# A change to a kernel

A Trainium2 kernel in raw Bass. Each change is traced through the code before it is run; then its result is given, and at the end why.

## The inputs

From the reference program:

~~~python
kernel_name = 'mk_sandwich_d1_jaxref_r8_51b853'
_drawn_inputs = setup_inputs
def setup_inputs(seed: int=0):
    np.random.seed(seed)
    _w = jnp.asarray
    def _L0_attn_setup():
        import jax, jax.numpy as jnp
        import numpy as np
        import math
        D_MODEL = 128
        NUM_HEADS = 16
        D_HEAD = D_MODEL // NUM_HEADS
        BATCH = 4
        SEQ = 256
        def _trunc_normal(key, shape, sd):
            return sd * jax.random.truncated_normal(key, -3.0, 3.0, shape, dtype=jnp.float32)
        key = jax.random.key(seed)
        kx, kq, kk, kv, ko = jax.random.split(key, 5)
        sd = (2.0 / (NUM_HEADS * D_HEAD + D_MODEL)) ** 0.5
        x = jax.random.normal(kx, (BATCH, SEQ, D_MODEL), dtype=jnp.float32)
        WQ = _trunc_normal(kq, (NUM_HEADS, D_HEAD, D_MODEL), sd)
        WK = _trunc_normal(kk, (NUM_HEADS, D_HEAD, D_MODEL), sd)
        WV = _trunc_normal(kv, (NUM_HEADS, D_HEAD, D_MODEL), sd)
        WO = _trunc_normal(ko, (NUM_HEADS, D_MODEL, D_HEAD), sd)
        return {'x': x, 'WQ': WQ, 'WK': WK, 'WV': WV, 'WO': WO}
    _L0_attn_in = _L0_attn_setup()
    def _L0_ffn_setup():
        import jax, jax.numpy as jnp
        import numpy as np
        E, D, F = (8, 128, 512)
        B, S = (4, 256)
        def _layernorm(x, g, b, eps=1e-05):
            mu = jnp.mean(x, axis=-1, keepdims=True)
            var = jnp.var(x, axis=-1, keepdims=True)
            return (x - mu) * jax.lax.rsqrt(var + eps) * g + b
        key = jax.random.key(seed)
        ks = jax.random.split(key, 5)
        return {'input_features': jax.random.normal(ks[0], (B, S, D), jnp.float32), 'centroids': jax.random.normal(ks[1], (E, D), jnp.float32) * 0.1, 'ln_g': jnp.ones((E, D), jnp.float32), 'ln_b': jnp.zeros((E, D), jnp.float32), 'w1': jax.random.normal(ks[2], (E, F, D), jnp.float32) * (1.0 / np.sqrt(D).astype(np.float32)), 'b1': jnp.zeros((E, F), jnp.float32), 'w2': jax.random.normal(ks[3], (E, D, F), jnp.float32) * (1.0 / np.sqrt(F).astype(np.float32)), 'b2': jnp.zeros((E, D), jnp.float32)}
    _L0_ffn_in = _L0_ffn_setup()
    _d = {'L0_attn_x': _L0_attn_in['x'], 'L0_attn_WQ': _L0_attn_in['WQ'], 'L0_attn_WK': _L0_attn_in['WK'], 'L0_attn_WV': _L0_attn_in['WV'], 'L0_attn_WO': _L0_attn_in['WO'], 'L0_ffn_centroids': _L0_ffn_in['centroids'], 'L0_ffn_ln_g': _L0_ffn_in['ln_g'], 'L0_ffn_ln_b': _L0_ffn_in['ln_b'], 'L0_ffn_w1': _L0_ffn_in['w1'], 'L0_ffn_b1': _L0_ffn_in['b1'], 'L0_ffn_w2': _L0_ffn_in['w2'], 'L0_ffn_b2': _L0_ffn_in['b2']}
    _x0 = _d['L0_attn_x']
    _d['L0_attn_x'] = jax.random.normal(jax.random.fold_in(jax.random.key(seed), 1), (16, 256, 128), dtype=_x0.dtype)
    del _x0
    return _d
def setup_inputs(seed=0):
    import zlib
    import numpy as np
    out = dict(_drawn_inputs(seed))
    spreads = {'L0_ffn_ln_g': (1.0, 0.2),
     'L0_ffn_ln_b': (0.0, 0.368),
     'L0_ffn_b1': (0.0, 0.375),
     'L0_ffn_b2': (0.0, 0.271)}
    factors = {}
    for name, (base, spread) in spreads.items():
        noise = np.random.default_rng([zlib.crc32(name.encode()), seed]).standard_normal(out[name].shape)
        drawn = base * np.exp(spread * noise) if base else spread * noise
        out[name] = jnp.asarray(drawn.astype(out[name].dtype))
    for name, factor in factors.items():
        out[name] = (out[name] * factor).astype(out[name].dtype)
    return out
~~~

## The kernel

This version passes the check below. Parts that the changes do not touch are left out, as marked.

~~~python
from contextlib import ExitStack
import numpy as np
import concourse.bass as bass
from concourse import mybir
ALU = mybir.AluOpType
ACT = mybir.ActivationFunctionType
AX_X = mybir.AxisListType.X
F32 = mybir.dt.float32
BF16 = mybir.dt.bfloat16
I32 = mybir.dt.int32
U32 = mybir.dt.uint32
P = 128
EPS = 1e-5
NEG = -1e30
class Nth:
    def __init__(self, k, trip=None, unroll=1):
        self.k, self.trip, self.unroll = k, trip, unroll
    def plus(self, n):
        return Nth(self.k + n, self.trip, self.unroll)
    def times(self, a, b=0):
        return a * self.k + b if self.trip is None else self.trip * (self.unroll * a) + (a * self.k + b)
    def turns(self, ring, a, b=0):
        here = a * (self.k // ring) + b
        return here if self.trip is None else self.trip * (self.unroll // ring * a) + here
    def slot(self, ring):
        assert self.trip is None or self.unroll % ring == 0
        return self.k % ring
    def follows(self, n):
        return self.k >= n
    def pick(self, table, width=1, step=1, b=0):
        at = self.times(step, b)
        if self.trip is None:
            return table[:, at:at + width]
        return table[:, bass.ds(at, width)]
def sandwich_kernel(nc, x, attn_w, w1t, w2t, ln_cols, b1_cols, b2, cent_t, out):
    B, SEQ, D = x.shape
    NH = 16
    DH = D // NH
    E, _, F = w1t.shape
    NT = B * SEQ // P
    FC = F // P
    NG = NH // 4
    SCALE = float(DH) ** -0.5
    ST = NT + E
    ROW = D + 1
    SP1 = F + 2 + FC
    assert D == P and SEQ == 2 * P and B % 2 == 0
    RING = 3
    UB, UT = 3, 4
# ... lines 50 to 52 left out
    z_dram = nc.dram_tensor("z_rows", (NT * P + ST * P, D), F32, kind="Internal").ap()
    qk_dram = nc.dram_tensor("qk_parts", (RING, 2, 3, DH, NH, SEQ), BF16, kind="Internal").ap()
    sh_dram = nc.dram_tensor("shift_rows", (RING, 2, 2, 8 * SEQ), BF16, kind="Internal").ap()
    with ExitStack() as ctx:
# ... lines 57 to 62 left out
        wat = sb("wat", [P, 4, D])
        w1_tab = sb("w1_tab", [P, E, SP1])
        w2_tab = sb("w2_tab", [P, E * FC * D])
        b2_tab = sb("b2_tab", [P, E * D])
        cent = sb("cent", [P, E])
# ... lines 68 to 70 left out
        before = sb("before", [P, P], BF16)
        onesb = sb("onesb", [P, P], BF16)
        mhalf = sb("mhalf", [P, NT])
        x_all = sb("x_all", [P, NT, D])
        late = sb("late", [P, NT * (D + ROW)])
        f_all = late[:, 0:NT * D].rearrange("p (t d) -> p t d", d=D)
        pay = late[:, NT * D:].rearrange("p (t d) -> p t d", d=ROW)
        fill = late[:, 0:ST * ROW].rearrange("p (t d) -> p t d", d=ROW)
        mvx = sb("mvx", [P, NT, 2])
        vex = sb("vex", [P, NT])
        rsx = sb("rsx", [P, NT])
        stx = sb("stx", [P, NT, 6])
        xn = sb("xn", [P, RING, 2, D])
# ... lines 84 to 99 left out
        yb = sb("yb", [P, RING, 2, D])
        yn = sb("yn", [P, 2, D])
        fb = sb("fb", [P, 2, D])
# ... lines 103 to 107 left out
        aff = sb("aff", [P, NT, E])
# ... lines 109 to 112 left out
        down = sb("down", [P, E])
        steps = sb("steps", [P, NT])
        slots = sb("slots", [P, ST])
        ntile = sb("ntile", [P, 4, E])
        tstart = sb("tstart", [P, E])
# ... lines 118 to 123 left out
        def carve(table, *shapes):
            flat = table[:].rearrange("p a b c d -> p (a b c d)" if len(table.shape) == 5 else
                                      "p a b c -> p (a b c)" if len(table.shape) == 4 else "p a b -> p (a b)")
            at, views = 0, []
            for shape in shapes:
                n = int(np.prod(shape))
                view = flat[:, at:at + n]
# ... lines 131 to 135 left out
                at += n
            return views
        hot, base, cnt, above, over = carve(p0, (NT, E), (NT, E), (2, NT, E), (E, NT), (ST, E))
        (hot_words,) = carve(p1, (NT * E // 2,))
        hotb = hot_words.bitcast(BF16).rearrange("p (t e) -> p t e", e=E)
        xs, w1s, nT, hs = carve(vaug, (4, ROW), (2, SP1), (2, P), (2, FC, P))
        (zo,) = carve(oT, (4, D))
        ids = sb("ids", [P, 4], I32)
        z_all = aug[:, 0:2 * NT * D].bitcast(F32).rearrange("p (t d) -> p t d", d=D)
        mvz = sb("mvz", [P, NT, 2])
        stz = sb("stz", [P, NT, 6])
        vez = sb("vez", [P, NT])
        rsz = sb("rsz", [P, NT])
        nbz = sb("nbz", [P, NT])
        S = ps("S", [P, 2, 512])
        ST0 = ps("ST0", [P, 4, SEQ])
# ... lines 152 to 158 stand in the diff
                 "ln_st ln_ag ln_ve ln_rs yn_d x2_d f_d fc_d pay_d fT_r fT_d aff_r aff_d id_in "
                 "ex_d hot_d cnt_r rt pos_d scat w1_d id_d xsT_r nT_d h_r ha_d hd_d z_r zo_d "
                 "zf_d st_z agg_z ve_z rs_z nb_z zn_d out_w tl").split()
        s = {n: sem(n) for n in names}
        qk_w = [sem(f"qk_w{p}") for p in range(RING)]
# ... lines 164 to 171 left out
        LAST = B - 1
        def part(p, c):
            return qkp[:, p, c:6 - c:5 - 2 * c, :]
        def hidden(p, c):
            return S[:, p, c * P:(c + 1) * P] if c < FC // 2 else ST0[:, 2 * p:2 * p + 2].rearrange("p a n -> p (a n)")[
                :, (c - FC // 2) * P:(c - FC // 2 + 1) * P]
        def wait_fixed(eng, name, value):
            if not isinstance(value, int):
                value = eng.compute_val(value)
            eng.wait_ge(s["consts"], 1)
            eng.wait_ge(name, value)
        def iterations(eng, step):
            first = UB + 1
            trips = (B - 3 - first) // UB
            for i in range(first):
                step(Nth(i))
            with eng.Fori(0, trips) as trip:
                for k in range(UB):
                    step(Nth(first + k, trip, UB))
            for i in range(first + trips * UB, B + 3):
                step(Nth(i))
        def tiles(eng, step):
            for k in range(-2, UT):
                step(Nth(k))
            with eng.Fori(0, ST // UT - 2) as trip:
                for k in range(UT):
                    step(Nth(UT + k, trip, UT))
            for k in range(ST - UT, ST):
                step(Nth(k))
        def at(i, stage):
            b = i.plus(stage)
            return b if 0 <= b.k <= LAST else None
# ... lines 204 to 212 stand in the diff
                if b.follows(RING):
                    wait_fixed(sp, aug_in[p], b.turns(RING, 96))
                sp.dma_start(qk_dram[p].rearrange("s c d h t -> (d h) (s c) t"), qkp[:, p]).then_inc(qk_w[p], 16)
            def parts_in(b):
                p = b.slot(RING)
                wait_fixed(sp, qk_w[p], b.turns(RING, 16, 16))
                if b.follows(RING):
                    wait_fixed(sp, s["st1_r"], b.times(NG, -NG * (RING - 1)))
                row = 0
                for n in (3, 2, 1):
                    rows = n * DH
                    sp.dma_start(qaug[row:row + rows, p], qk_dram[p, 0, 0:n].rearrange("c d h t -> (c d) h t"))\
                        .then_inc(aug_in[p], 16)
                    sp.dma_start(kaug[row:row + rows, p], qk_dram[p, 1, 3 - n:3].rearrange("c d h t -> (c d) h t"))\
                        .then_inc(aug_in[p], 16)
                    row += rows
            def shift(b, half):
                p = b.slot(RING)
                wait_fixed(sp, s["sh_d"], b.times(2, half + 1))
                if b.follows(RING):
                    wait_fixed(sp, sh_in[half], b.times(16, -16 * (RING - 1)))
                sp.dma_start(sh_dram[p, half].rearrange("c (r t) -> (c r) t", t=P), nmT[:, p, half])\
                    .then_inc(sh_w[half], 16)
                wait_fixed(sp, sh_w[half], b.times(16, 16))
                if b.follows(RING):
                    wait_fixed(sp, s["st1_r"], b.times(NG, -NG * (RING - 1)))
                sp.dma_start(qaug[SHIFT:P, p, 8 * half:8 * half + 8],
                             sh_dram[p, half].rearrange("c (h t) -> c h t", t=SEQ)).then_inc(sh_in[half], 16)
            parts_out(Nth(0))
            sp.wait_ge(s["qzero"], 1)
            sp.wait_ge(s["kone"], 1)
            parts_in(Nth(0))
            parts_out(Nth(1))
            sp.wait_ge(s["qzero"], 3)
            sp.wait_ge(s["kone"], 3)
# ... lines 248 to 267 stand in the diff
                        .then_inc(s["w_ffn"], 16)
                if i.k == 1:
                    sp.wait_ge(s["ids_r"], 3)
                    sp.dma_start(xs_dram.rearrange("(t p) d -> p t d", p=P), fill[:, :, :]).then_inc(s["zero_w"], 16)
            iterations(sp, step)
            sp.wait_ge(s["scat"], 16 * NT)
            def rows_in(t):
                p = t.slot(4)
                if t.follows(4):
                    wait_fixed(sp, s["id_d"], t.times(1, -3))
                    wait_fixed(sp, s["xsT_r"], t.times(1, -3))
                if t.trip is None:
# ... lines 280 to 282 left out
                sp.dma_start(xs[:, p], src).then_inc(xs_in[p], 16)
            for t in range(UT):
                rows_in(Nth(t))
            with sp.Fori(0, ST // UT - 1) as trip:
                for k in range(UT):
                    rows_in(Nth(UT + k, trip, UT))
            for p in range(4):
                sp.wait_ge(z_sc[p], 4 * ST)
            for c in range(NT // 4):
                sp.dma_start(z_all[:, 4 * c:4 * c + 4, :],
                             z_dram[4 * c * P:4 * (c + 1) * P, :].rearrange("(t p) d -> p t d", p=P)).then_inc(z_in[c], 16)
            ov = out.rearrange("b (t p) d -> p (b t) d", p=P)
            for c in range(NT // 4):
                sp.wait_ge(s["out_w"], c + 1)
                sp.dma_start(ov[:, 4 * c:4 * c + 4, :], x_all[:, 4 * c:4 * c + 4, :]).then_inc(out_s, 16)
            sp.wait_ge(out_s, 16 * (NT // 4))
        @block.gpsimd
        def _(pool):
            g = nc.gpsimd
            two_ones = float(np.array([0x3F803F80], np.uint32).view(np.float32)[0])
            g.memset(ident[:, :], 0.0).then_inc(s["pmem"], 1)
            g.memset(mhalf[:, :], -0.5).then_inc(s["consts"], 1)
            pool.wait_ge(s["pmem"], 1)
            g.affine_select(out=ident[:, :], in_=ident[:, :], compare_op=ALU.not_equal, fill=1.0, base=0,
# ... lines 307 to 313 stand in the diff
            g.memset(onesb[:, :], 1.0).then_inc(s["consts"], 1)
            g.tensor_copy(identb[:, :], ident[:, :]).then_inc(s["consts"], 1)
            pool.wait_ge(s["pmem"], 3)
            g.affine_select(out=causal[:, :, :], in_=causal[:, :, :], compare_op=ALU.is_ge, fill=NEG, base=0,
                            pattern=[[0, 4], [-1, P]], channel_multiplier=1).then_inc(s["consts"], 1)
            g.affine_select(out=before[:, :], in_=before[:, :], compare_op=ALU.is_gt, fill=0.0, base=0,
                            pattern=[[1, P]], channel_multiplier=-1).then_inc(s["consts"], 1)
            def low(b):
                p = b.slot(RING)
                pool.wait_ge(s["mid_d"], b.times(1, 1))
                if b.follows(RING):
                    pool.wait_ge(qk_w[p], b.turns(RING, 16))
                g.tensor_tensor(part(p, 2), res1[:, :, :], part(p, 1), op=ALU.subtract).then_inc(s["parts_d"], 1)
# ... lines 327 to 335 left out
            def power(b, n):
                pool.wait_ge(s["ln_ve"], b.times(3, n + 1))
                g.tensor_tensor(rs_ln[:, n], ve_ln[:, n], mhalf[:, 0:2], op=ALU.pow).then_inc(s["ln_rs"], 1)
            low(Nth(0))
            g.memset(kaug[:, 1].bitcast(F32), two_ones).then_inc(s["kone"], 1)
# ... lines 341 to 347 stand in the diff
                   allow_small_or_imprecise_dtypes=True).then_inc(s["consts"], 1)
            g.iota(steps[:, :], [[P, NT]], base=0, channel_multiplier=0,
                   allow_small_or_imprecise_dtypes=True).then_inc(s["consts"], 1)
            g.iota(slots[:, :], [[1, ST]], base=0, channel_multiplier=0,
                   allow_small_or_imprecise_dtypes=True).then_inc(s["consts"], 1)
# ... lines 353 to 358 stand in the diff
                    select(t, 0)
                if t:
# ... lines 361 to 368 stand in the diff
                    power(ln, 1)
                if t:
# ... lines 371 to 376 stand in the diff
                    g.tensor_copy(pay[:, :, D:ROW].bitcast(I32).rearrange("p t o -> p (t o)"), tokid[:, :])\
                        .then_inc(s["id_in"], 1)
            iterations(pool, step)
            pool.wait_ge(s["pay_d"], B)
# ... lines 381 to 390 left out
            for t in range(UT):
                rows_out(Nth(t))
            with pool.Fori(0, ST // UT - 1) as trip:
                for k in range(UT):
                    rows_out(Nth(UT + k, trip, UT))
            for c in range(NT // 4):
                q = slice(4 * c, 4 * c + 4)
                pool.wait_ge(s["ve_z"], c + 1)
                g.tensor_tensor(rsz[:, q], vez[:, q], mhalf[:, 0:4], op=ALU.pow).then_inc(s["rs_z"], 1)
                if c >= 1:
                    q = slice(4 * c - 4, 4 * c)
                    pool.wait_ge(s["zn_d"], c)
                    g.tensor_tensor(x_all[:, q], x_all[:, q], f_all[:, q], op=ALU.add).then_inc(s["out_w"], 1)
            q = slice(NT - 4, NT)
            pool.wait_ge(s["zn_d"], NT // 4)
            g.tensor_tensor(x_all[:, q], x_all[:, q], f_all[:, q], op=ALU.add).then_inc(s["out_w"], 1)
        @block.scalar
        def _(act):
            a = nc.scalar
            def xnT_out(b):
                p = b.slot(RING)
                act.wait_ge(s["xnT_r"], b.times(1, 1))
                if b.follows(RING):
                    act.wait_ge(s["v_r"], b.times(1, 1 - RING))
                a.activation(xnT[:, p], M[:, 0:SEQ], ACT.Copy).then_inc(s["xnT_d"], 1)
            def high(b):
                p = b.slot(RING)
                act.wait_ge(s["qk_r"], b.times(1, 1))
                if b.follows(RING):
                    act.wait_ge(qk_w[p], b.turns(RING, 16))
                a.activation(part(p, 0), M[:, :].rearrange("p (s t) -> p s t", s=2), ACT.Copy).then_inc(s["hi_d"], 1)
            def middle(b):
                p = b.slot(RING)
                act.wait_ge(s["r1_d"], b.times(1, 1))
                a.activation(part(p, 1), res1[:, :, :], ACT.Copy).then_inc(s["mid_d"], 1)
            def shift_out(b, half):
                act.wait_ge(s["shT_r"], b.times(2, half + 1))
                if b.follows(RING):
                    act.wait_ge(sh_w[half], b.times(16, 16 * (1 - RING)))
                a.activation(nmT[:, b.slot(RING), half], M[:, 0:P // 2].bitcast(BF16)[0:32, 0:P], ACT.Copy).then_inc(s["sh_d"], 1)
            def v_out(b):
# ... lines 432 to 435 left out
                else:
                    act.wait_ge(s["vones"], p + 1)
                a.activation(vaug[:, p, :, :, 0:DH], M[:, 0:SEQ].rearrange("p (t h d) -> p t h d", t=2, d=DH),
                             ACT.Copy).then_inc(s["v_d"], 1)
            def exp_near(i, gr):
                act.wait_ge(s["st0_r"], i.times(NG, gr + 1))
                if i.k > 0 or gr >= 2:
                    act.wait_ge(s["pv"], i.times(NG, gr - 1))
                a.activation(p0[:, gr % 2], ST0[:, :, :], ACT.Exp, scale=SCALE).then_inc(s["exp0"], 1)
            def exp_far(i, gr):
                act.wait_ge(s["st1_r"], i.times(NG, gr + 1))
                a.activation(p1[:, gr % 2], ST1[:, :, :], ACT.Exp, scale=SCALE).then_inc(s["exp1"], 1)
            def o_out(i, half):
                act.wait_ge(s["pv"], i.times(NG, 2 * half + 2))
                if i.follows(1):
                    act.wait_ge(s["otr_r"], i.times(2))
                a.activation(oT[:, 2 * half:2 * half + 2], O[:, half], ACT.Copy).then_inc(s["o_ev"], 1)
# ... lines 453 to 462 left out
            def f_copy(i):
                act.wait_ge(s["f_d"], i.times(1, 1))
                if i.k == 0:
                    act.wait_ge(s["zero_w"], 16)
                a.activation(i.pick(f_all, 2, 2), fb[:, :, :], ACT.Copy).then_inc(s["fc_d"], 1)
            def fT_out(i):
                act.wait_ge(s["fT_r"], i.times(1, 1))
                if i.follows(1):
                    act.wait_ge(s["aff_r"], i.times(1))
                a.activation(fT[:, :, :], M[:, 0:SEQ].rearrange("p (t n) -> p t n", t=2), ACT.Copy).then_inc(s["fT_d"], 1)
            def aff_out(i):
                act.wait_ge(s["aff_r"], i.times(1, 1))
                a.activation(i.pick(aff, 2, 2), M[:, 0:2 * E].rearrange("p (t e) -> p t e", e=E), ACT.Copy).then_inc(s["aff_d"], 1)
            for n in (0, 1):
                xnT_out(Nth(n))
                high(Nth(n))
# ... lines 479 to 517 stand in the diff
                    onT_out(old)
                if t:
# ... lines 520 to 525 stand in the diff
            def enter(t):
                p = t.slot(2)
                act.wait_ge(s["w1_d"], t.times(1, 1))
                act.wait_ge(s["xsT_r"], t.times(1, 1))
                if t.follows(2):
                    act.wait_ge(s["h_r"], t.times(2, -2))
                a.activation(nT[:, p], (M, ST1[:, 0])[p][:, 0:P], ACT.Identity, scale=w1s[:, p, F:F + 1],
                             bias=w1s[:, p, F + 1:F + 2]).then_inc(s["nT_d"], 1)
            def relu(t):
# ... lines 535 to 538 left out
                for c in range(FC // 2):
                    last = a.activation(hs[:, p, c], hidden(p, c), ACT.Relu, bias=w1s[:, p, F + 2 + c:F + 3 + c])
# ... lines 541 to 553 left out
        def _(pe):
            mm = nc.tensor.matmul
            m_free = [[]]
            def take_m():
                for name, value in m_free[0]:
                    pe.wait_ge(s[name], value)
            def transpose_x(b):
                take_m()
                pe.wait_ge(s["xn_r"], b.times(1, 1))
                for t in (0, 1):
                    last = nc.tensor.transpose(M[:, t * P:(t + 1) * P], xn[:, b.slot(RING), t], ident[:, :])
                last.then_inc(s["xnT_r"], 1)
                m_free[0] = [("xnT_d", b.times(1, 1))]
            def project_qk(b):
                take_m()
                pe.wait_ge(s["xnT_d"], b.times(1, 1))
                for w in (0, 1):
                    last = mm(M[:, w * SEQ:(w + 1) * SEQ], wat[:, w], xnT[:, b.slot(RING)], start=True, stop=True)
                last.then_inc(s["qk_r"], 1)
                m_free[0] = [("hi_d", b.times(1, 1)), ("r1_d", b.times(1, 1))]
            def project_v(b):
# ... lines 575 to 579 left out
                m_free[0] = [("v_d", b.times(1, 1))]
            def transpose_shift(b, half):
                take_m()
                pe.wait_ge(s["nm_d"], b.times(2, half + 1))
                nc.tensor.transpose(M[:, 0:P // 2].bitcast(BF16)[0:32, 0:P],
                                    nmp[:, b.slot(RING), half].rearrange("p c r -> p (c r)"), identb[:, :]).then_inc(s["shT_r"], 1)
                m_free[0] = [("sh_d", b.times(2, half + 1))]
            def scores_by_query(b, gr, u):
                p = b.slot(RING)
                n = 3 * gr + u
                if n == 0:
                    pe.wait_ge(aug_in[p], b.turns(RING, 96, 96))
                if b.k > 0 or n >= 2:
                    pe.wait_ge(s["red"], b.times(12, n - 1))
                bank = S[:, n % 2]
                q, k = qaug[0:SHIFT, p], kaug[0:SHIFT, p]
                if u == 0:
                    mm(bank, identb[:, :], causal[:, :, :], start=True, stop=False)
                    for j in range(4):
                        h = 4 * gr + j
                        last = mm(bank[:, j * P:(j + 1) * P], q[:, h, 0:P], k[:, h, 0:P], start=False, stop=(j == 3))
                else:
                    mm(bank.rearrange("p (j c n) -> p j c n", j=2, c=2)[:, :, 1], identb[:, :], causal[:, 0:2],
                       start=True, stop=False)
                    for j in range(2):
                        h = 4 * gr + 2 * (u - 1) + j
                        for kb in (0, 1):
                            last = mm(bank[:, j * SEQ + kb * P:j * SEQ + (kb + 1) * P], q[:, h, P:SEQ],
                                      k[:, h, kb * P:(kb + 1) * P], start=False, stop=(j == 1 and kb == 1))
                last.then_inc(s["s_r"], 1)
# ... lines 610 to 642 left out
            def transpose_o(i, qb):
# ... lines 644 to 648 left out
                m_free[0] = [("on_d", i.times(2, qb + 1))]
            def transpose_on(i):
# ... lines 651 to 655 left out
                m_free[0] = [("onT_d", i.times(1, 1))]
            def project_o(i):
                take_m()
                for qb in (0, 1):
                    last = mm(M[:, qb * P:(qb + 1) * P], onT[:, qb * P:(qb + 1) * P], wat[:, 3], start=True, stop=True)
                last.then_inc(s["y_r"], 1)
                m_free[0] = [("y_d", i.times(1, 1))]
            def transpose_f(i):
                take_m()
                pe.wait_ge(s["f_d"], i.times(1, 1))
                for t in (0, 1):
                    last = nc.tensor.transpose(M[:, t * P:(t + 1) * P], fb[:, t], ident[:, :])
                last.then_inc(s["fT_r"], 1)
                m_free[0] = [("fT_d", i.times(1, 1))]
            def affinities(i):
# ... lines 671 to 677 stand in the diff
                m_free[0] = [("aff_d", i.times(1, 1))]
            pe.wait_ge(s["consts"], 2)
            pe.wait_ge(s["w_attn"], 16)
            for n in (0, 1):
                transpose_x(Nth(n))
# ... lines 683 to 705 stand in the diff
                        transpose_shift(nxt, 0)
                    if gr == 3 and old:
                        transpose_on(old)
                    if t:
# ... lines 710 to 735 stand in the diff
            mm(M[:, 0:NT * E], before[:, :], hb, start=True, stop=True)
            mm(M[:, NT * E:2 * NT * E], onesb[:, :], hb, start=True, stop=True).then_inc(s["cnt_r"], 1)
            pe.wait_ge(s["rt"], 1)
            def enter(t):
                p = t.slot(2)
# ... lines 741 to 743 left out
                nc.tensor.transpose((M, ST1[:, 0])[p][:, 0:P], xs[:, t.slot(4), 0:D], ident[:, :]).then_inc(s["xsT_r"], 1)
            def up(t):
                p = t.slot(2)
                pe.wait_ge(s["nT_d"], t.times(1, 1))
                for c in range(FC):
# ... lines 749 to 753 left out
            def down_(t):
                p = t.slot(2)
                if t.trip is None:
                    e = pe.value_load(eidx[0:1, t.k:t.k + 1], min_val=0, max_val=E - 1)
                else:
                    e = pe.value_load(eidx[0:1, bass.ds(t.times(1), 1)], min_val=0, max_val=E - 1)
# ... lines 760 to 762 left out
                for c in range(FC):
                    if c == FC // 2:
                        pe.wait_ge(s["hd_d"], t.times(1, 1))
                    last = mm(O[:, p, 0, 0:D], hs[:, p, c], w2_tab[:, bass.ds(e * (FC * D) + c * D, D)],
                              start=(c == 0), stop=(c == FC - 1))
# ... lines 768 to 777 left out
        def _(dve):
            v = nc.vector
            def x_stats(lo, hi, n):
                for t in range(lo, hi):
                    last = v.bn_stats(stx[:, t], x_all[:, t])
                last.then_inc(s["st_x"], 1)
                dve.wait_ge(s["st_x"], n)
                for t in range(lo, hi):
                    last = v.bn_aggr(mvx[:, t], stx[:, t])
                last.then_inc(s["agg_x"], 1)
                dve.wait_ge(s["agg_x"], n)
# ... lines 789 to 795 stand in the diff
            def normalise_x(b):
                p = b.slot(RING)
                if b.follows(RING):
                    dve.wait_ge(s["xnT_r"], b.times(1, 1 - RING))
                for t in (0, 1):
                    src = b.pick(x_all, 1, 2, t).rearrange("p o d -> p (o d)")
                    last = v.tensor_scalar(xn[:, p, t], src, b.pick(mvx, 1, 2, t)[:, :, 0], b.pick(rsx, 1, 2, t),
                                           ALU.subtract, ALU.mult)
                last.then_inc(s["xn_r"], 1)
            def residue(b):
                dve.wait_ge(s["hi_d"], b.times(1, 1))
                if b.follows(1):
                    dve.wait_ge(s["parts_d"], b.times(1))
                v.tensor_tensor(res1[:, :, :], M[:, :].rearrange("p (s t) -> p s t", s=2), part(b.slot(RING), 0),
                                ALU.subtract).then_inc(s["r1_d"], 1)
# ... lines 811 to 838 left out
            def ln_src(b, n):
                if n == 0:
                    return lambda t: yb[:, b.slot(RING), t]
                if n == 1:
                    return lambda t: b.pick(x_all, 1, 2, t).rearrange("p o d -> p (o d)")
# ... lines 844 to 866 left out
            def add_y(b):
                dve.wait_ge(s["yn_d"], b.times(1, 1))
                xb = b.pick(x_all, 2, 2)
                v.tensor_tensor(xb, xb, yn[:, :, :], ALU.add).then_inc(s["x2_d"], 1)
            dve.wait_ge(s["rs_x"], 1)
            normalise_x(Nth(0))
            normalise_x(Nth(1))
            v.memset(qaug[:, 1].bitcast(F32), 0.0).then_inc(s["qzero"], 1)
# ... lines 875 to 882 stand in the diff
            v.memset(vaug[:, 1, :, :, DH:DH + 1], 1.0).then_inc(s["vones"], 1)
            v.memset(vaug[:, 2, :, :, DH:DH + 1], 1.0).then_inc(s["vones"], 1)
            for gr in range(NG):
                for u in range(3):
# ... lines 887 to 895 stand in the diff
                    maxima(nxt, 0, 0)
                if l3:
                    if l3.k == 0:
                        dve.wait_ge(s["zero_w"], 16)
                    ln_apply(l3, 2, lambda t: l3.pick(pay, 1, 2, t).rearrange("p o d -> p (o d)")[:, 0:D], "pay_d")
                if l2:
                    ln_stats(l2, 0)
                if nxt:
                    maxima(nxt, 0, 1)
                if l2:
                    ln_aggregate(l2, 0)
                if nxt:
# ... lines 908 to 915 stand in the diff
                    divide(old, 0)
                if nxt:
                    maxima(nxt, 1, 1)
                if l2:
                    if l2.follows(1):
                        dve.wait_ge(s["x2_d"], l2.times(1))
                    ln_apply(l2, 0, lambda t: yn[:, t], "yn_d")
                if old:
                    divide(old, 1)
# ... lines 925 to 927 left out
                if l2:
                    add_y(l2)
                if nxt:
                    maxima(nxt, 2, 0)
                if l2:
                    ln_stats(l2, 1)
                if nxt:
                    maxima(nxt, 2, 1)
                if l2:
                    ln_aggregate(l2, 1)
                if nxt:
                    maxima(nxt, 2, 2)
                if l2:
                    ln_variance(l2, 1)
# ... lines 942 to 944 left out
                if l2:
                    if l2.follows(1):
                        dve.wait_ge(s["fT_r"], l2.times(1))
                        dve.wait_ge(s["fc_d"], l2.times(1))
                    ln_apply(l2, 1, lambda t: fb[:, t], "f_d")
                    ln_stats(l2, 2)
                if nxt:
                    maxima(nxt, 3, 2)
                if l2:
                    ln_aggregate(l2, 2)
                if nxt:
# ... lines 956 to 961 stand in the diff
                chain[0] += 1
                ins.then_inc(s["tl"], 1)
                dve.wait_ge(s["tl"], chain[0])
            dve.wait_ge(s["aff_d"], B)
            dve.wait_ge(s["consts"], 9)
            link(v.tensor_reduce(amax[:, :], aff[:, :, :], op=ALU.max, axis=AX_X))
            by_t = amax[:, :].unsqueeze(2).to_broadcast([P, NT, E])
            link(v.tensor_tensor(hot[:, :, :], aff[:, :, :], by_t, ALU.is_equal))
            link(v.tensor_tensor(hot[:, :, :], hot[:, :, :], down[:, :].unsqueeze(1).to_broadcast([P, NT, E]), ALU.mult))
            link(v.tensor_reduce(key[:, :], hot[:, :, :], op=ALU.max, axis=AX_X))
            link(v.tensor_tensor(hot[:, :, :], hot[:, :, :], key[:, :].unsqueeze(2).to_broadcast([P, NT, E]), ALU.is_equal))
            v.tensor_copy(hotb[:, :, :], hot[:, :, :]).then_inc(s["hot_d"], 1)
            dve.wait_ge(s["cnt_r"], 1)
            v.tensor_copy(base[:, :, :], M[:, 0:NT * E].rearrange("p (t e) -> p t e", e=E))
            link(v.tensor_copy(cnt[:, 0], M[:, NT * E:2 * NT * E].rearrange("p (t e) -> p t e", e=E)))
# ... lines 977 to 983 left out
            link(v.tensor_tensor(above[:, :, :], cnt[:, cur, NT - 1].unsqueeze(2).to_broadcast([P, E, NT]),
                                 steps[:, :].unsqueeze(1).to_broadcast([P, E, NT]), ALU.is_gt))
            link(v.tensor_reduce(ntile[:, 0], above[:, :, :], op=ALU.add, axis=AX_X))
            tcur, n = 0, 1
            while n < E:
                v.tensor_copy(ntile[:, tcur + 1, 0:n], ntile[:, tcur, 0:n])
                link(v.tensor_tensor(ntile[:, tcur + 1, n:E], ntile[:, tcur, n:E], ntile[:, tcur, 0:E - n], ALU.add))
# ... lines 991 to 993 left out
            link(v.tensor_tensor(base[:, :, :], base[:, :, :], tstart[:, :].unsqueeze(1).to_broadcast([P, NT, E]), ALU.add))
# ... lines 995 to 997 left out
            link(v.tensor_tensor(over[:, :, :], slots[:, :].unsqueeze(2).to_broadcast([P, ST, E]),
                                 ntile[:, tcur].unsqueeze(1).to_broadcast([P, ST, E]), ALU.is_ge))
            link(v.tensor_reduce(esel[:, :], over[:, :, :], op=ALU.add, axis=AX_X))
            link(v.tensor_scalar(esel[:, :], esel[:, :], float(E - 1), None, ALU.min))
            v.tensor_copy(eidx[:, :], esel[:, :]).then_inc(s["rt"], 1)
            dve.wait_ge(s["ex_d"], 1)
# ... lines 1004 to 1010 stand in the diff
            def weights(t):
                p = t.slot(2)
                e = expert(t)
                if t.follows(2):
# ... lines 1015 to 1017 left out
                v.tensor_copy(w1s[:, p], w1_tab[:, bass.ds(e, 1), :].rearrange("p o n -> p (o n)")).then_inc(s["w1_d"], 1)
            def relu(t):
# ... lines 1020 to 1024 left out
                for c in range(FC // 2, FC):
                    last = v.tensor_scalar(hs[:, p, c], hidden(p, c), w1s[:, p, F + 2 + c:F + 3 + c], 0.0, ALU.add, ALU.max)
                last.then_inc(s["hd_d"], 1)
            def leave(t):
# ... lines 1029 to 1033 left out
                v.tensor_copy(ids[:, q:q + 1], xs[:, q, D:ROW].bitcast(I32)).then_inc(s["id_d"], 1)
                dve.wait_ge(s["z_r"], t.times(1, 1))
                v.tensor_tensor(zo[:, q], O[:, t.slot(2), 0, 0:D], b2_tab[:, bass.ds(e * D, D)], ALU.add).then_inc(s["zo_d"], 1)
# ... lines 1037 to 1069 left out
def kernel(L0_attn_x, L0_attn_WQ, L0_attn_WK, L0_attn_WV, L0_attn_WO, L0_ffn_centroids, L0_ffn_ln_g, L0_ffn_ln_b,
# ... lines 1071 to 1078 left out
    w1t = np.asarray(L0_ffn_w1).transpose(0, 2, 1)
    w2t = np.asarray(L0_ffn_w2).reshape(e, d, f // 128, 128).transpose(3, 0, 2, 1).reshape(128, -1)
    ln_cols = np.stack([np.asarray(L0_ffn_ln_g), np.asarray(L0_ffn_ln_b)], axis=-1).transpose(1, 0, 2)
    b1_cols = np.asarray(L0_ffn_b1).reshape(e, f // 128, 128).transpose(2, 0, 1)
    arrays = {"x": L0_attn_x, "attn_w": attn_w, "w1t": w1t, "w2t": w2t, "ln_cols": ln_cols, "b1_cols": b1_cols,
              "b2": L0_ffn_b2, "cent_t": np.asarray(L0_ffn_centroids).T}
# ... lines 1085 to 1093 left out
~~~

## The check

Each version is built for the chip and then run in the instruction-level simulator with its race detector on. The run must end, and the outputs must be finite and agree with the reference within bounds. A version can fail by a data race, a semaphore race, a deadlock, NaN or inf, wrong values, a read of memory that it has not written, or a refusal by the build. The simulator fills memory that was never written with NaN and refuses most reads of bytes that still belong to an earlier tile. The race detector takes semaphore waits and drains, with what follows from them, as order. Queue order serves between TensorE's matmuls and transposes, except in the row-tile case below; on another engine it does not order a compute instruction's write after an earlier compute instruction's read, whatever the distance. It also counts as data races, when nothing orders them, two engines on one PSUM bank and 32-partition quadrant, reads included; two matmuls from different row tiles of one tiling mode into one bank and quadrant; and two Pool instructions in which different Q7 cores both read or both write the same 16 partitions, the cores being counted from each operand's start partition. A wait on an engine's compute instruction covers its earlier compute instructions. Most reads of SBUF or PSUM bytes last written under another tensor's name are refused, padding included.

## Change 1, to the kernel above

~~~diff
--- before.py
+++ after.py
@@ -152,7 +152,7 @@
         ST1 = ps("ST1", [P, 4, P])
         O = ps("O", [P, 2, 2, SEQ])
         M = ps("M", [P, 512])
-        names = ("w_attn w_ffn x_in x_rest qzero kone zero_w ids_r consts pmem dmem vmem vones "
+        names = ("w_attn w_cent w_ffn x_in x_rest qzero kone zero_w ids_r consts pmem dmem vmem vones "
                  "st_x agg_x ve_x rs_x xn_r xnT_r xnT_d qk_r hi_d r1_d mid_d parts_d "
                  "v_r v_d s_r red nm_hi nm_d shT_r sh_d st0_r st1_r exp0 exp1 sel0 sel1 pv o_ev "
                  "otr_r rden_d on_d onT_r onT_d y_r y_d "
@@ -204,9 +204,9 @@
         @block.sync
         def _(sp):
             xv = x.rearrange("b (t p) d -> p (b t) d", p=P)
-            sp.dma_start(x_all[:, 0:4, :], xv[:, 0:4, :]).then_inc(s["x_in"], 16)
+            sp.dma_start(x_all[:, 0:2 * RING, :], xv[:, 0:2 * RING, :]).then_inc(s["x_in"], 16)
             sp.dma_start(wat[:, :, :], attn_w.rearrange("k p n -> p k n")).then_inc(s["w_attn"], 16)
-            sp.dma_start(x_all[:, 4:NT, :], xv[:, 4:NT, :]).then_inc(s["x_rest"], 16)
+            sp.dma_start(x_all[:, 2 * RING:NT, :], xv[:, 2 * RING:NT, :]).then_inc(s["x_rest"], 16)
             def parts_out(b):
                 p = b.slot(RING)
                 wait_fixed(sp, s["parts_d"], b.times(1, 1))
@@ -248,20 +248,21 @@
             parts_in(Nth(1))
             shift(Nth(0), 0)
             def step(i):
+                if b := at(i, 2):
+                    parts_out(b)
                 if b := at(i, 0):
                     shift(b, 1)
+                if b := at(i, 2):
+                    parts_in(b)
                 if b := at(i, 1):
                     shift(b, 0)
-                if b := at(i, 2):
-                    parts_out(b)
-                    parts_in(b)
-                if i.k < 4:
-                    for e in (2 * i.k, 2 * i.k + 1):
-                        sp.dma_start(w1_tab[:, e, 0:F], w1t[e]).then_inc(s["w_ffn"], 16)
-                        sp.dma_start(w2_tab[:, e * FC * D:(e + 1) * FC * D], w2t[:, e * FC * D:(e + 1) * FC * D])\
-                            .then_inc(s["w_ffn"], 16)
+                if i.trip is None and i.k <= B:
+                    e = i.k if i.k <= UB else i.k - (B + 1 - E)
+                    sp.dma_start(w1_tab[:, e, 0:F], w1t[e]).then_inc(s["w_ffn"], 16)
+                    sp.dma_start(w2_tab[:, e * FC * D:(e + 1) * FC * D], w2t[:, e * FC * D:(e + 1) * FC * D])\
+                        .then_inc(s["w_ffn"], 16)
                 if i.k == 0:
-                    sp.dma_start(cent[:, :], cent_t).then_inc(s["w_ffn"], 16)
+                    sp.dma_start(cent[:, :], cent_t).then_inc(s["w_cent"], 16)
                     sp.dma_start(w1_tab[:, :, F:F + 2], ln_cols).then_inc(s["w_ffn"], 16)
                     sp.dma_start(w1_tab[:, :, F + 2:SP1], b1_cols).then_inc(s["w_ffn"], 16)
                     sp.dma_start(b2_tab[:, :], b2.rearrange("(o e) d -> o (e d)", o=1).to_broadcast([P, E * D]))\
@@ -307,7 +308,7 @@
                             pattern=[[-1, P]], channel_multiplier=1).then_inc(s["consts"], 1)
             pool.wait_ge(s["consts"], 2)
             pool.wait_ge(s["ve_x"], 1)
-            g.tensor_tensor(rsx[:, 0:4], vex[:, 0:4], mhalf[:, 0:4], op=ALU.pow).then_inc(s["rs_x"], 1)
+            g.tensor_tensor(rsx[:, 0:2 * RING], vex[:, 0:2 * RING], mhalf[:, 0:2 * RING], op=ALU.pow).then_inc(s["rs_x"], 1)
             g.memset(kaug[:, 0].bitcast(F32), two_ones).then_inc(s["kone"], 1)
             g.memset(causal[:, :, :], 0.0).then_inc(s["pmem"], 1)
             g.memset(before[:, :], 1.0).then_inc(s["pmem"], 1)
@@ -341,7 +342,7 @@
             g.memset(kaug[:, 2].bitcast(F32), two_ones).then_inc(s["kone"], 1)
             low(Nth(1))
             pool.wait_ge(s["ve_x"], 2)
-            g.tensor_tensor(rsx[:, 4:NT], vex[:, 4:NT], mhalf[:, 4:NT], op=ALU.pow).then_inc(s["rs_x"], 1)
+            g.tensor_tensor(rsx[:, 2 * RING:NT], vex[:, 2 * RING:NT], mhalf[:, 2 * RING:NT], op=ALU.pow).then_inc(s["rs_x"], 1)
             g.iota(tokid[:, :], [[P, NT]], base=0, channel_multiplier=1).then_inc(s["ids_r"], 1)
             g.iota(dumpid[:, :], [[P, ST]], base=NT * P, channel_multiplier=1).then_inc(s["dmem"], 1)
             g.iota(down[:, :], [[-1, E]], base=E, channel_multiplier=0,
@@ -353,6 +354,7 @@
             g.memset(fill[:, :, 0:D], 0.0).then_inc(s["ids_r"], 1)
             pool.wait_ge(s["dmem"], 1)
             g.tensor_copy(fill[:, :, D:ROW].bitcast(I32).rearrange("p t o -> p (t o)"), dumpid[:, :]).then_inc(s["ids_r"], 1)
+            low(Nth(2))
             def step(i):
                 t, ln = at(i, 0), at(i, -2)
                 if t:
@@ -361,8 +363,6 @@
                     select(t, 1)
                 if ln:
                     power(ln, 0)
-                if b := at(i, 2):
-                    low(b)
                 if t:
                     select(t, 2)
                 if ln:
@@ -371,6 +371,8 @@
                     select(t, 3)
                 if ln:
                     power(ln, 2)
+                if b := at(i, 3):
+                    low(b)
                 if i.k == 3:
                     pool.wait_ge(s["zero_w"], 16)
                     pool.wait_ge(s["ids_r"], 1)
@@ -479,39 +481,40 @@
                 middle(Nth(n))
                 if n == 0:
                     v_out(Nth(n))
+            xnT_out(Nth(2))
             shift_out(Nth(0), 0)
+            high(Nth(2))
+            middle(Nth(2))
             def step(i):
-                t, new, nxt, old, ln = at(i, 0), at(i, 2), at(i, 1), at(i, -1), at(i, -3)
+                t, new, nxt, old, ln = at(i, 0), at(i, 3), at(i, 1), at(i, -1), at(i, -3)
                 if t:
                     exp_near(t, 0)
+                    shift_out(t, 1)
+                    exp_far(t, 0)
+                if old:
+                    o_out(old, 1)
+                if ln:
+                    fT_out(ln)
+                if t:
+                    exp_near(t, 1)
+                if ln:
+                    f_copy(ln)
+                if t:
+                    exp_far(t, 1)
+                if ln:
+                    aff_out(ln)
+                if t:
+                    exp_near(t, 2)
+                if nxt:
+                    shift_out(nxt, 0)
+                if t:
+                    exp_far(t, 2)
                 if new:
                     xnT_out(new)
                 if t:
-                    exp_far(t, 0)
-                    shift_out(t, 1)
-                if old:
-                    o_out(old, 1)
-                if new:
-                    high(new)
-                if t:
-                    exp_near(t, 1)
-                    exp_far(t, 1)
-                if new:
-                    middle(new)
-                if ln:
-                    f_copy(ln)
-                    fT_out(ln)
-                if t:
-                    exp_near(t, 2)
-                if nxt:
-                    shift_out(nxt, 0)
-                if t:
-                    exp_far(t, 2)
                     o_out(t, 0)
                 if nxt:
                     v_out(nxt)
-                if ln:
-                    aff_out(ln)
                 if t:
                     exp_near(t, 3)
                 if old:
@@ -520,6 +523,9 @@
                     exp_far(t, 3)
                 if old:
                     y_out(old)
+                if new:
+                    high(new)
+                    middle(new)
             iterations(act, step)
             act.wait_ge(s["hot_d"], 1)
             a.activation(eneg[:, :], amax[:, :], ACT.Exp, scale=-1.0).then_inc(s["ex_d"], 1)
@@ -671,7 +677,7 @@
                 take_m()
                 pe.wait_ge(s["fT_d"], i.times(1, 1))
                 if i.k == 0:
-                    pe.wait_ge(s["w_ffn"], 16 * (2 * E + 4))
+                    pe.wait_ge(s["w_cent"], 16)
                 for t in (0, 1):
                     last = mm(M[:, t * E:(t + 1) * E], fT[:, t], cent[:, :], start=True, stop=True)
                 last.then_inc(s["aff_r"], 1)
@@ -683,23 +689,28 @@
                 project_qk(Nth(n))
                 if n == 0:
                     project_v(Nth(n))
+            transpose_x(Nth(2))
             pe.wait_ge(s["consts"], 6)
             for gr in range(NG):
                 for u in range(3):
                     scores_by_query(Nth(0), gr, u)
                 if gr == 1:
                     transpose_shift(Nth(0), 0)
+                if gr == 2:
+                    project_qk(Nth(2))
             def step(i):
-                t, new, nxt, old, ln = at(i, 0), at(i, 2), at(i, 1), at(i, -1), at(i, -3)
-                if UB < i.k < B + 2:
+                t, new, nxt, old, ln = at(i, 0), at(i, 3), at(i, 1), at(i, -1), at(i, -3)
+                if UB < i.k < B - 2:
+                    m_free[0] = [("hi_d", i.times(1, 3)), ("r1_d", i.times(1, 3))]
+                elif B - 2 <= i.k < B + 2:
                     m_free[0] = [("y_d", i.times(1, -1))]
                 for gr in range(NG):
                     if t:
                         scores_near(t, gr)
                     if nxt:
                         scores_by_query(nxt, gr, 0)
-                    if gr == 0 and new:
-                        transpose_x(new)
+                    if gr == 0 and t:
+                        transpose_shift(t, 1)
                     if gr == 1 and old:
                         transpose_o(old, 0)
                     if gr == 2 and nxt:
@@ -710,26 +721,26 @@
                         scores_far(t, gr)
                     if nxt:
                         scores_by_query(nxt, gr, 1)
-                    if gr == 0 and t:
-                        transpose_shift(t, 1)
                     if gr == 0 and old:
                         weigh_values(old, 3)
                     if gr > 0 and t:
                         weigh_values(t, gr - 1)
+                    if gr == 0 and ln:
+                        transpose_f(ln)
                     if gr == 1 and old:
                         transpose_o(old, 1)
+                    if gr == 2 and new:
+                        transpose_x(new)
+                    if gr == 3 and old:
+                        project_o(old)
+                    if nxt:
+                        scores_by_query(nxt, gr, 2)
+                    if gr == 1 and ln:
+                        affinities(ln)
                     if gr == 2 and nxt:
                         project_v(nxt)
-                    if nxt:
-                        scores_by_query(nxt, gr, 2)
-                    if gr == 0 and new:
+                    if gr == 3 and new:
                         project_qk(new)
-                    if gr == 1 and ln:
-                        transpose_f(ln)
-                    if gr == 2 and ln:
-                        affinities(ln)
-                    if gr == 3 and old:
-                        project_o(old)
             iterations(pe, step)
             pe.wait_ge(s["hot_d"], 1)
             hb = hotb[:, :, :].rearrange("p t e -> p (t e)")
@@ -789,7 +800,7 @@
                 v.tensor_scalar_add(vex[:, lo:hi], mvx[:, lo:hi, 1], EPS).then_inc(s["ve_x"], 1)
             v.memset(qaug[:, 0].bitcast(F32), 0.0).then_inc(s["qzero"], 1)
             dve.wait_ge(s["x_in"], 16)
-            x_stats(0, 4, 1)
+            x_stats(0, 2 * RING, 1)
             v.memset(vaug[:, 0], 0.0).then_inc(s["vmem"], 1)
             dve.wait_ge(s["vmem"], 1)
             v.memset(vaug[:, 0, :, :, DH:DH + 1], 1.0).then_inc(s["vones"], 1)
@@ -875,8 +886,9 @@
             residue(Nth(0))
             v.memset(qaug[:, 2].bitcast(F32), 0.0).then_inc(s["qzero"], 1)
             residue(Nth(1))
+            normalise_x(Nth(2))
             dve.wait_ge(s["x_rest"], 16)
-            x_stats(4, NT, 2)
+            x_stats(2 * RING, NT, 2)
             v.memset(vaug[:, 1], 0.0)
             v.memset(vaug[:, 2], 0.0).then_inc(s["vmem"], 1)
             dve.wait_ge(s["vmem"], 2)
@@ -887,9 +899,11 @@
                     maxima(Nth(0), gr, u)
                 if gr % 2:
                     shift_parts(Nth(0), gr // 2)
+                if gr == 2:
+                    residue(Nth(2))
             dve.wait_ge(s["rs_x"], 2)
             def step(i):
-                new, nxt, old, l2, l3 = at(i, 2), at(i, 1), at(i, -1), at(i, -2), at(i, -3)
+                new, nxt, old, l2, l3 = at(i, 3), at(i, 1), at(i, -1), at(i, -2), at(i, -3)
                 if new:
                     normalise_x(new)
                 if nxt:
@@ -908,8 +922,6 @@
                     maxima(nxt, 0, 2)
                 if l2:
                     ln_variance(l2, 0)
-                if new:
-                    residue(new)
                 if nxt:
                     maxima(nxt, 1, 0)
                 if old:
@@ -956,6 +968,8 @@
                     shift_parts(nxt, 1)
                 if l2:
                     ln_variance(l2, 2)
+                if new:
+                    residue(new)
             iterations(dve, step)
             chain = [0]
             def link(ins):
@@ -1004,7 +1018,7 @@
             link(v.tensor_scalar_add(eneg[:, :], eneg[:, :], 1.0))
             link(v.reciprocal(alpha[:, :], eneg[:, :]))
             dve.wait_ge(s["rt"], 1)
-            dve.wait_ge(s["w_ffn"], 16 * (2 * E + 4))
+            dve.wait_ge(s["w_ffn"], 16 * (2 * E + 3))
             def expert(t):
                 src = eidx[0:1, t.k:t.k + 1] if t.trip is None else eidx[0:1, bass.ds(t.times(1), 1)]
                 return dve.value_load(src, min_val=0, max_val=E - 1)
~~~

### Trace

1. The hunks, in order:
 - Names: new semaphore `w_cent`.
 - SP loads: the `x_all` split moves from tile 4 to tile `2 * RING` = 6 (`x_in`, `x_rest`).
 - SP step: `parts_out`(i+2) moves first and `parts_in`(i+2) goes between the two shifts; weight loads are spread over other steps; `cent` goes to `w_cent`.
 - Pool: `rsx` split at 6; `low(Nth(2))` in the prologue; in the step, `low` is for i+3 and comes last.
 - ACT: `xnT_out`, `high`, `middle` of batch 2 in the prologue; `new` becomes i+3; order rebuilt.
 - PE: `affinities` waits `w_cent`; batch 2 is transposed and projected in the prologue; `m_free` override altered; order of M users altered.
 - DVE: stats split; `normalise_x(2)` and `residue(2)` in the prologue; `residue(new)` last in the step; `w_ffn` target 2E+3.

2. Constants. B=16, NT=32, E=8, ST=40, RING=UB=3. `iterations` has first=4 and trips=(16-3-4)//3=3, so steps 0..3 are plain, 4..12 are looped and 13..18 are plain. `at(i, 3)` in the loop gives 7..15; step 12 yields batch 15 = LAST, and step 13 yields 16, so None. Step 0 yields 3, and the prologue covers 0, 1 and 2. Every batch is projected once.

3. Is the statistics split consistent? `x_in` fills tiles 0..5, `x_stats(0, 6, 1)` reads those, and `vex[:, 0:6]` feeds the Pool pow with `mhalf[:, 0:6]`, which has 32 columns. `normalise_x(2)` reads tiles 4 and 5 after `dve.wait_ge(s["rs_x"], 1)`. `normalise_x(3)` in step 0 follows `rs_x` 2. The split closes.

4. Weight counts. `i.trip is None and i.k <= B` holds for k=0..3 and 13..16. Then e=k, or k-(16+1-8)=k-9, which is 4..7. That makes 16 DMAs plus ln_cols, b1 and b2, so 19 = 2E+3. DVE waits 16*19 and it is reachable. `cent` has its own 16.
 PE lost its full `w_ffn` wait, yet `down_` reads `w2_tab`. Is that read ordered? `weights` on DVE comes after DVE's `w_ffn` wait and increments `w1_d`; ACT `enter` waits `w1_d` and increments `nT_d`; PE `up(t)` waits `nT_d` before the PE reads in `down_(t)`. Order follows from waits. `b2_tab` and `w1_tab` are read by DVE itself. Closed.

5. Prologue on M. PE order: x0, qk0, v0, x1, qk1, x2, shift(0,0), qk2. ACT order: xnT0, high0, middle0, v0, xnT1, high1, middle1, xnT2, `shift_out(0,0)`, high2, middle2. They agree. `transpose_x(2)` takes M after `hi_d` 2 and `r1_d` 2. `project_qk(2)` comes after gr 2 of batch 0's scores and waits `sh_d` 1; `shift_parts(0,0)` on DVE comes at gr 1, earlier.
 DVE `residue(2)` comes after the gr 2 maxima and waits `hi_d` 3 and `parts_d` 2. `low(1)` on Pool precedes the wait on `ve_x` 2, so it depends on no later DVE work. `low(2)` waits `mid_d` 3; the `ids_r` increments precede it. No cycle.

6. M in a step. PE order: shift(t,1), f(ln), o(old,0), o(old,1), aff(ln), shift(nxt,0), x(new), v(nxt), on(old), y(old), qk(new). ACT's readers: `shift_out`(t,1), fT, aff, `shift_out`(nxt,0), xnT, v, onT, y, high. DVE's `divide` calls serve the o's. The sequences agree.
 Can exp work between them block? Near0 precedes `shift_out(t,1)`, and its scores come first on PE. `fT_out` needs `transpose_f`, which follows `weigh_values(old, 3)`; its exponentials were issued by ACT in the preceding step. `aff_out` stands before near2, and `affinities` precedes gr 2 on PE. `xnT_out` stands after far2, and `scores_far(t, 2)` precedes `transpose_x`. `o_out(t,0)` wants `pv` 4t+2, from `weigh_values(t,1)` in gr 2. No reversal appears.

7. `m_free` across steps. After step i-1 the last user is `project_qk(i+2)`, released by `hi_d` and `r1_d` at i+3: exactly `i.times(1, 3)`, for i=4..13. At i=13 the value is 16, for batch 15. At i=14, step 13 has no `new`; its last user is `project_o(12)`, released by `y_d` 13 = i-1. At i=17, `y_d` 16 matches `project_o(15)`. At i=18 the natural value is `aff_d` 15 from `affinities(14)`. For i≤3 the natural list is right; at step 0 it is `hi_d` 3, `r1_d` 3. So the bank is never rewritten under a reader.

8. Rings with a batch one step earlier. For b=i+3:
 - `normalise_x` waits `xnT_r` b-2, so batch b-3's transpose is done.
 - `xnT_out` waits `v_r` b-2, and `project_v(i)` ran in step i-1.
 - `high` and `low` wait `qk_w[p]` at 16*(b//3); for b=3 that is 16, from `parts_out(0)`. In the loop, k=7 gives 32+16*trip, right for 7, 10 and 13.
 - `res1` is guarded by `parts_d` b, so `low(b-1)` is done, which also follows `middle(b-1)`.
 Closed.

9. SP order. Step i: `parts_out(i+2)` waits `parts_d` i+3, from `low(i+2)`, last in Pool step i-1 (prologue for i=0). Could the scores needing `shift(i,1)` block that? `low(i+2)` depends on step i-1's ACT tail, so it does not depend on step i. `parts_in(i+2)` waits `st1_r` 4(i+2)-8=4i, i.e. all `scores_far` of i-1, which last used that slot; `scores_by_query` of i-1 is earlier on PE. It is needed at step i+1 by `aug_in`. Slot 2's first fill follows `qzero` 3 and `kone` 3.

10. DVE and Pool. `residue(new)` last waits `hi_d`, while PE's qk comes after sbq(3,2), which needs only maxima already earlier on DVE. Power(ln,2) on Pool precedes `low(new)`, so `ln_apply(l3,2)` next step is served. `ln_apply(l2,0)` needs Pool after select(t,1), hence far1 on ACT; PE issues `scores_far(t,1)` before `affinities`, which waits on the later divide. No loop.

11. ACT's `f_copy` still precedes the same batch's `aff_out`, so `aff_d` B still covers `f_all`. `fb` is rewritten only after `fT_r` and `fc_d`. The tail carves over `p0` and `vaug` follow `aff_d` 16, two steps after the last `weigh_values`. The hidden bodies of `scores_near` and `scores_far` are unchanged; their `sh_in` waits are left out.

12. Weighing: no fault was found. The riskiest access is the unwaited-looking `w2_tab` read, closed by `w_ffn` → `w1_d` → `nT_d`; next is M reuse at the loop edge, closed by `i.times(1, 3)`. The forecast is a pass, with the left-out wait lines as residual risk.

Verdict before the run: it passes the check (chance of passing: 88 in 100).

### Result

The version passed the check.

## Why change 1 passed

A near version deadlocked:

~~~text
DeadlockException: Deadlock detected!
simulate(): machine quiescent with 21 timeline(s) still parked — deadlock:
  The program has branches, so an instruction said to be still to come may never run.
  Core 0: DVE is stuck at I-6285 (TensorLoad, kernel.py:1024): w_ffn (Sem102) is 272 and must be >= 304. Everything found on this core that adds to it has run; SP I-457 (DMACopy, kernel.py:262) is the last in program order.
  Core 0: SP is stuck at I-475 (EventSemaphore, just before kernel.py:284): id_d (Sem170) is 0 and must be >= 1. DVE I-6353 (TensorCopy, kernel.py:1048) would add 1, but comes 25 instructions after I-6285, where DVE is stuck; 11 more instructions would add to it.
[cut]
~~~

From that version to this one:

~~~diff
--- before.py
+++ after.py
@@ -257,6 +257,6 @@
                 if b := at(i, 1):
                     shift(b, 0)
-                if i.trip is None and i.k < B:
-                    e = i.k if i.k < UB + 1 else i.k - (B - E)
+                if i.trip is None and i.k <= B:
+                    e = i.k if i.k <= UB else i.k - (B + 1 - E)
                     sp.dma_start(w1_tab[:, e, 0:F], w1t[e]).then_inc(s["w_ffn"], 16)
                     sp.dma_start(w2_tab[:, e * FC * D:(e + 1) * FC * D], w2t[:, e * FC * D:(e + 1) * FC * D])\
~~~

The weight loads now run only where `i.trip is None`, so the unlooped steps must cover all eight experts. With B = 16, `iterations` leaves steps 0..3 and 13..18 plain. `if i.trip is None and i.k <= B` admits 0..3 and 13..16, and `i.k - (B + 1 - E)` is `i.k - 9`, giving experts 4..7. That is 16 copies, plus three others on `w_ffn`: 19 × 16 = 304, exactly `16 * (2 * E + 3)`.

The near version used `i.k < B` with `i.k - (B - E)`. Plain steps 13..15 then gave experts 5, 6 and 7, and expert 4 was never loaded: 14 + 3 = 17 copies, 272. The message says this: `w_ffn` is 272 and must be >= 304, and everything that adds to it has run. SP's wait on `id_d` follows from DVE being stuck.

The rule comes from the code and the message: a wait above the sum of all increments never ends.

The M bank is the other sensitive place. The override `("hi_d", i.times(1, 3)), ("r1_d", i.times(1, 3))` names the last user's release for steps 4..13, and `y_d` takes over from step 14.

On a chip. No chip run of this version is shown, and a pass in the simulator leaves that open.

The trace in hindsight. The forecast was right. Step 4 decided it: it listed plain steps 0..3 and 13..16, experts 4..7 and 19 copies, the very count the near version misses by two. No conclusion is false; steps 1 and 9 call `low` last in the Pool step, but at `i.k == 3` the copy of `tokid` into `pay` follows it, which changes nothing in the argument. Step 4's order of `down_(t)` after `up(t)` rests on the left-out tile loop; step 10's "after select(t,1), hence far1" rests on the left-out body of `select`; step 11 leaves the `sh_in` waits open. The pass settles these for the simulator. Step 12 ranked the `w2_tab` read first, while the near version broke on the load count.

To carry over. When loads guarded by `trip is None` are spread over a partly looped schedule, list the plain step numbers, map each to its index, and compare the total increments with the wait's target.
